# Edge-filter softplus in the convolution: positive part, bias handling and PSUM hand-back redistributed between ScalarE, VectorE and TensorE

A Trainium2 kernel in raw Bass, reviewed for correctness before it was run.

## The reference

~~~python
import numpy as np
import jax
import jax.numpy as jnp
def _softmax(x, axis=-1):
    return jax.nn.softmax(x, axis=axis)
def _gelu(x):
    return jax.nn.gelu(x, approximate=True)
def _silu(x):
    return jax.nn.silu(x)
def _sigmoid(x):
    return jax.nn.sigmoid(x)
def _layernorm(x, axis=-1, eps=1e-05):
    m = jnp.mean(x, axis=axis, keepdims=True)
    v = jnp.var(x, axis=axis, keepdims=True)
    return (x - m) / jnp.sqrt(v + eps)
def _scatter_add(tgt, idx, src, axis=0):
    return tgt.at[idx].add(src)
def _segment_sum(src, seg, n):
    return jax.ops.segment_sum(src, seg, n)
kernel_name = 'mk_gnn_resnorm_d2_gnn_r8_c708e9'
def setup_inputs(seed: int=0):
    np.random.seed(seed)
    _w = jnp.asarray
    def _rec_inputs():
        import jax
        import jax.numpy as jnp
        _gk = jax.random.key(seed)
        x = -0.0003713 + 1 * jax.random.normal(jax.random.fold_in(_gk, 1), (12500, 128), jnp.float32)
        src = jax.random.randint(jax.random.fold_in(_gk, 2), (200000,), 0, 12500, jnp.int32)
        dst = jnp.minimum((12500 * jax.random.uniform(jax.random.fold_in(_gk, 3), (200000,)) ** 2.0).astype(jnp.int32), 99999)
        _o = jnp.argsort(dst, stable=True)
        src = src[_o]
        dst = dst[_o]
        edge_attr3_1x32 = jax.random.uniform(jax.random.fold_in(_gk, 12), (200000, 1, 32), jnp.float32, 0.0, 1)
        edge_type_5 = jax.random.randint(jax.random.fold_in(_gk, 14), (200000,), 0, 5, jnp.int32)
        edge_weight1 = jax.random.uniform(jax.random.fold_in(_gk, 15), (200000, 1), jnp.float32, 0.0, 1)
        return (x, src, dst, edge_attr3_1x32, edge_type_5, edge_weight1)
    x, src, dst, edge_attr3_1x32, edge_type_5, edge_weight1 = _rec_inputs()
    def _L0_gnn_setup():
        import jax, jax.numpy as jnp
        import numpy as np
        N, E, D, T = (12500, 200000, 128, 5)
        EPS = 1e-05
        def _bn(x, gamma, beta):
            mu = jnp.mean(x, axis=0)
            var = jnp.mean((x - mu) ** 2, axis=0)
            return gamma * (x - mu) * jax.lax.rsqrt(var + EPS) + beta
        def _round(x, w, b, gamma, beta, src, dst, etype):
            h = jax.nn.relu(_bn(x, gamma, beta))
            h = jnp.einsum('nd,od->no', h, w) + b
            h3 = h.reshape(N, T, D)
            msg = h3[src, etype]
            return jax.ops.segment_sum(msg, dst, num_segments=N)
        key = jax.random.key(seed)
        ks = jax.random.split(key, 8)
        scale = 1.0 / np.sqrt(D)
        return {'features': jax.random.normal(ks[0], (N, D), dtype=jnp.float32), 'src': jax.random.randint(ks[1], (E,), 0, N, dtype=jnp.int32), 'dst': jax.random.randint(ks[2], (E,), 0, N, dtype=jnp.int32), 'etype': jax.random.randint(ks[3], (E,), 0, T, dtype=jnp.int32), 'w1': jax.random.normal(ks[4], (T * D, D), dtype=jnp.float32) * scale, 'b1': jnp.zeros((T * D,), dtype=jnp.float32), 'g1': jnp.ones((D,), dtype=jnp.float32), 'be1': jnp.zeros((D,), dtype=jnp.float32), 'w2': jax.random.normal(ks[5], (T * D, D), dtype=jnp.float32) * scale, 'b2': jnp.zeros((T * D,), dtype=jnp.float32), 'g2': jnp.ones((D,), dtype=jnp.float32), 'be2': jnp.zeros((D,), dtype=jnp.float32)}
    _L0_gnn_all = _L0_gnn_setup()
    _L0_gnn_in = {k: v for k, v in _L0_gnn_all.items() if k in ('w1', 'b1', 'g1', 'be1', 'w2', 'b2', 'g2', 'be2')}
    del _L0_gnn_all
    def _L1_gnn_setup():
        import jax, jax.numpy as jnp
        import numpy as np
        LOG2 = 0.6931471805599453
        def ssp(x):
            return jax.nn.softplus(x) - LOG2
        N_ATOMS = 12500
        N_PAIRS = 200000
        F_ATOM = 128
        F_FILT = 128
        N_RBF = 32
        key = jax.random.key(seed)
        ks = jax.random.split(key, 12)
        s = lambda k, fan_in, shape: jax.random.normal(k, shape, dtype=jnp.float32) / np.sqrt(fan_in)
        return {'x': jax.random.normal(ks[0], (N_ATOMS, F_ATOM), dtype=jnp.float32), 'pairlist': jax.random.randint(ks[1], (2, N_PAIRS), 0, N_ATOMS), 'f_ij': jax.random.uniform(ks[2], (N_PAIRS, 1, N_RBF), dtype=jnp.float32), 'f_ij_cutoff': jax.random.uniform(ks[3], (N_PAIRS, 1), dtype=jnp.float32), 'W_in': s(ks[4], F_ATOM, (F_ATOM, F_FILT)), 'Wf1': s(ks[5], N_RBF, (N_RBF, F_FILT)), 'bf1': jnp.zeros((F_FILT,), dtype=jnp.float32), 'Wf2': s(ks[6], F_FILT, (F_FILT, F_FILT)), 'bf2': jnp.zeros((F_FILT,), dtype=jnp.float32), 'Wo1': s(ks[7], F_FILT, (F_FILT, F_ATOM)), 'bo1': jnp.zeros((F_ATOM,), dtype=jnp.float32), 'Wo2': s(ks[8], F_ATOM, (F_ATOM, F_ATOM)), 'bo2': jnp.zeros((F_ATOM,), dtype=jnp.float32)}
    _L1_gnn_all = _L1_gnn_setup()
    _L1_gnn_in = {k: v for k, v in _L1_gnn_all.items() if k in ('W_in', 'Wf1', 'bf1', 'Wf2', 'bf2', 'Wo1', 'bo1', 'Wo2', 'bo2')}
    del _L1_gnn_all
    return {'x': x, 'src': src, 'dst': dst, 'edge_attr3_1x32': edge_attr3_1x32, 'edge_type_5': edge_type_5, 'edge_weight1': edge_weight1, 'L0_gnn_w1': _L0_gnn_in['w1'], 'L0_gnn_b1': _L0_gnn_in['b1'], 'L0_gnn_g1': _L0_gnn_in['g1'], 'L0_gnn_be1': _L0_gnn_in['be1'], 'L0_gnn_w2': _L0_gnn_in['w2'], 'L0_gnn_b2': _L0_gnn_in['b2'], 'L0_gnn_g2': _L0_gnn_in['g2'], 'L0_gnn_be2': _L0_gnn_in['be2'], 'L1_gnn_W_in': _L1_gnn_in['W_in'], 'L1_gnn_Wf1': _L1_gnn_in['Wf1'], 'L1_gnn_bf1': _L1_gnn_in['bf1'], 'L1_gnn_Wf2': _L1_gnn_in['Wf2'], 'L1_gnn_bf2': _L1_gnn_in['bf2'], 'L1_gnn_Wo1': _L1_gnn_in['Wo1'], 'L1_gnn_bo1': _L1_gnn_in['bo1'], 'L1_gnn_Wo2': _L1_gnn_in['Wo2'], 'L1_gnn_bo2': _L1_gnn_in['bo2']}
def reference(x, src, dst, edge_attr3_1x32, edge_type_5, edge_weight1, L0_gnn_w1, L0_gnn_b1, L0_gnn_g1, L0_gnn_be1, L0_gnn_w2, L0_gnn_b2, L0_gnn_g2, L0_gnn_be2, L1_gnn_W_in, L1_gnn_Wf1, L1_gnn_bf1, L1_gnn_Wf2, L1_gnn_bf2, L1_gnn_Wo1, L1_gnn_bo1, L1_gnn_Wo2, L1_gnn_bo2):
    import jax
    import jax.numpy as jnp
    def _L0_gnn_ref(features, src, dst, etype, w1, b1, g1, be1, w2, b2, g2, be2):
        import jax, jax.numpy as jnp
        import numpy as np
        N, E, D, T = (12500, 200000, 128, 5)
        EPS = 1e-05
        def _bn(x, gamma, beta):
            mu = jnp.mean(x, axis=0)
            var = jnp.mean((x - mu) ** 2, axis=0)
            return gamma * (x - mu) * jax.lax.rsqrt(var + EPS) + beta
        def _round(x, w, b, gamma, beta, src, dst, etype):
            h = jax.nn.relu(_bn(x, gamma, beta))
            h = jnp.einsum('nd,od->no', h, w) + b
            h3 = h.reshape(N, T, D)
            msg = h3[src, etype]
            return jax.ops.segment_sum(msg, dst, num_segments=N)
        h_new = _round(features, w1, b1, g1, be1, src, dst, etype)
        h_new = _round(h_new, w2, b2, g2, be2, src, dst, etype)
        return h_new + features
    def _L1_gnn_ref(x, pairlist, f_ij, f_ij_cutoff, W_in, Wf1, bf1, Wf2, bf2, Wo1, bo1, Wo2, bo2):
        import jax, jax.numpy as jnp
        import numpy as np
        LOG2 = 0.6931471805599453
        def ssp(x):
            return jax.nn.softplus(x) - LOG2
        N_ATOMS = 12500
        N_PAIRS = 200000
        F_ATOM = 128
        F_FILT = 128
        N_RBF = 32
        idx_i, idx_j = (pairlist[0], pairlist[1])
        h = x @ W_in
        W_ij = ssp(f_ij[:, 0, :] @ Wf1 + bf1) @ Wf2 + bf2
        W_ij = W_ij * f_ij_cutoff
        x_ij = h[idx_j] * W_ij
        out = jax.ops.segment_sum(x_ij, idx_i, num_segments=x.shape[0])
        return ssp(out @ Wo1 + bo1) @ Wo2 + bo2
    edge_index = jnp.stack([src, dst])
    x = _layernorm(x + _L0_gnn_ref(x, src, dst, edge_type_5, L0_gnn_w1, L0_gnn_b1, L0_gnn_g1, L0_gnn_be1, L0_gnn_w2, L0_gnn_b2, L0_gnn_g2, L0_gnn_be2), axis=-1)
    x = _layernorm(x + _L1_gnn_ref(x, edge_index, edge_attr3_1x32, edge_weight1, L1_gnn_W_in, L1_gnn_Wf1, L1_gnn_bf1, L1_gnn_Wf2, L1_gnn_bf2, L1_gnn_Wo1, L1_gnn_bo1, L1_gnn_Wo2, L1_gnn_bo2), axis=-1)
    return x
_drawn_inputs = setup_inputs
def setup_inputs(seed=0):
    import zlib
    import numpy as np
    out = dict(_drawn_inputs(seed))
    spreads = {'L0_gnn_b1': (0.0, 0.1),
     'L0_gnn_g1': (1.0, 0.2),
     'L0_gnn_be1': (0.0, 0.1),
     'L0_gnn_b2': (0.0, 0.1),
     'L0_gnn_g2': (1.0, 0.2),
     'L0_gnn_be2': (0.0, 0.1),
     'L1_gnn_bf1': (0.0, 0.1),
     'L1_gnn_bf2': (0.0, 0.1),
     'L1_gnn_bo1': (0.0, 0.1),
     'L1_gnn_bo2': (0.0, 0.1)}
    factors = {}
    for name, (base, spread) in spreads.items():
        noise = np.random.default_rng([zlib.crc32(name.encode()), seed]).standard_normal(out[name].shape)
        drawn = base * np.exp(spread * noise) if base else spread * noise
        out[name] = jnp.asarray(drawn.astype(out[name].dtype))
    for name, factor in factors.items():
        out[name] = (out[name] * factor).astype(out[name].dtype)
    return out
~~~

## The kernel before

This version passed the check below.

Parts that the change does not touch are left out, as marked.

~~~python
import numpy as np
import concourse.bass as bass
from concourse import mybir
from contextlib import ExitStack
N, E, D, T, RBF = 12500, 200000, 128, 5, 32
EPS = 1e-5
P = 128
TD = T * D
WINDOW = 128
GROUP_TILES = 4
GROUP_EDGES = GROUP_TILES * P
HALF_TILES = 2 * GROUP_TILES
ITER_TILES = 2 * HALF_TILES
COLS_HALF = HALF_TILES * P
ITERS = -(-E // (ITER_TILES * P))
HALVES = 2 * ITERS + 2
TILES = ITERS * ITER_TILES
GATHER_SLOTS = 4
PAIRS = ITERS // 2
MSG_SLOTS = 4
MSG_COLS = 20 * 512
COLS = TILES + GATHER_SLOTS * HALF_TILES
LAST_TILES = -(-E // P) - (TILES - HALF_TILES)
GROUPS = TILES // GROUP_TILES
RANGE_PARTS = GROUPS // GROUP_TILES
BLOCKS = -(-N // P)
NPAD = BLOCKS * P
WIDE = 512
WIDE_STEPS = -(-N // WIDE)
CHUNKS = -(-NPAD // WIDE)
NBUF = CHUNKS * WIDE
X_PARTS = 5
X_COLS = N // X_PARTS
BN_CHUNK = 500
SLOTS = 6
OUT_SLOTS = 8
TRANS_ITERS = BLOCKS // SLOTS
LOOP4Y = (CHUNKS - 1) // 4
LOOP8Y = (CHUNKS - 1) // OUT_SLOTS
STORE_LAG = 5
POOL_CHUNKS = CHUNKS - 6
HIGH = BLOCKS
HOT = GROUP_TILES * HIGH
ROW = D + 16
STEP_SLOTS = 8
HOT_SLOTS = 4
PART_ENDS = (36, 68, ITERS)
PARTS = len(PART_ENDS)
PART_STARTS = (0,) + PART_ENDS[:-1]
FIRST_ITERS, LAST_START = PART_ENDS[0], PART_ENDS[PARTS - 2]
GROUPS_IN = [(end - start) * GROUP_TILES for start, end in zip(PART_STARTS, PART_ENDS)]
STEPS_IN = [g + BLOCKS - 1 for g in GROUPS_IN]
BESIDE = ITERS - FIRST_ITERS - 1
TABLE_ITERS = 10
CHUNKS_IN = CHUNKS - 1
CHUNK_ITERS = ITERS - CHUNKS_IN
RAW_ITERS = (5, 5)
RAW_TILES = max(RAW_ITERS) * ITER_TILES
RAW_TWICE = 2 * 16
TURNED = CHUNKS
RAW_BEFORE = (0, RAW_ITERS[0] * ITER_TILES)
FIRST_STEPS = BESIDE * STEP_SLOTS
STEP_STARTS = [(start - FIRST_ITERS) * STEP_SLOTS for start in PART_ENDS[:-1]] + [FIRST_STEPS]
STEPS = FIRST_STEPS + STEPS_IN[-1]
STEPS_KEPT = [end - start for start, end in zip(STEP_STARTS, STEP_STARTS[1:] + [STEPS])]
STEP_LOOPS = (STEPS_IN[-1] - 2) // STEP_SLOTS
STEP_COLS = STEPS + 7
FAR = 1.0e6
EXP_LN_SET = 6
CONSTANTS = 18
# ... lines 71 to 75 left out
def gnn_program(nc, dram, out):
    f32, bf16, i32, i16, u8 = mybir.dt.float32, mybir.dt.bfloat16, mybir.dt.int32, mybir.dt.int16, mybir.dt.uint8
    ALU, ACT, AX = mybir.AluOpType, mybir.ActivationFunctionType, mybir.AxisListType
    ds = bass.ds
    ctx = ExitStack()
    with ctx:
        def sb(name, shape, dt=f32):
            return ctx.enter_context(nc.sbuf_tensor(name, shape, dt))
        def pb(name, shape):
            return ctx.enter_context(nc.psum_tensor(name, shape, f32))
        def sem(name):
            return ctx.enter_context(nc.semaphore(name))
        table = [nc.dram_tensor(f"messages_{i}", (NPAD, TD), f32).ap() for i in range(2)]
        node_rows = nc.dram_tensor("node_rows", (NPAD, D), f32).ap()
        htable = nc.dram_tensor("h_in", (NBUF, D), f32).ap()
        x1_rows = nc.dram_tensor("x1_rows", (CHUNKS * P, WIDE), f32).ap()
        sorted_rows = nc.dram_tensor("sorted_rows", (TILES * P, ROW), f32).ap()
        dst_rows = nc.dram_tensor("dst_rows", (RANGE_PARTS + 1, 4 * GROUP_EDGES), i16).ap()
        base_dram = nc.dram_tensor("group_base", (RANGE_PARTS, 4), i32).ap()
        span_dram = nc.dram_tensor("group_span", (RANGE_PARTS, 4), i32).ap()
# ... lines 96 to 112 left out
        ones_d = sb("ones_d", [P, P])
        iota_f = sb("iota_f", [P, WIDE])
        part_i = sb("part_i", [P, 1], i32)
        part_f = sb("part_f", [P, 1])
        w_types = [sb(f"w_types_{i}", [P, TD]) for i in range(2)]
        b_types = [sb(f"b_types_{i}", [P, TD]) for i in range(2)]
        gamma = [sb(f"gamma_{i}", [P, 1]) for i in range(2)]
        beta = [sb(f"beta_{i}", [P, 1]) for i in range(2)]
        w_in = sb("w_in", [P, D])
        ident = sb("ident", [P, P])
        wf1 = sb("wf1", [2 * RBF, D])
        bf1 = sb("bf1", [P, 1])
        bf1_below = sb("bf1_below", [P, 1])
        wf2 = sb("wf2", [P, D])
        bias, filter_bias = (sb(name, [1, D]) for name in ("bias", "filter_bias"))
        bias_parts, filter_parts = (sb(name, [1, 3, D], bf16) for name in ("bias_parts", "filter_parts"))
        bias_rows, filter_rows = (sb(name, [3, D], bf16) for name in ("bias_rows", "filter_rows"))
        ones_rows = sb("ones_rows", [3, P], bf16)
        cut_stage = sb("cut_stage", [P, 2, HALF_TILES])
        wo1 = sb("wo1", [P, D])
        bo1 = sb("bo1", [P, 1])
        wo2 = sb("wo2", [P, D])
        src_high = sb("src_high", [P, COLS], bf16)
        earlier = sb("earlier", [P, P], bf16)
        ones_b = sb("ones_b", [P, P], bf16)
# ... lines 138 to 217 left out
        ps_a = [banks[:, 2 * i * WIDE:2 * (i + 1) * WIDE] for i in range(3)]
        ps_b = [banks[:, (4 + i) * WIDE:(5 + i) * WIDE] for i in range(4)]
        ps_z = [ps_a[0][:, j * WIDE:(j + 1) * WIDE] for j in range(2)]
        ps_w = [ps_a[1][:, j * WIDE:(j + 1) * WIDE] for j in range(2)]
        sum_banks = [(ps_b[0], ps_b[1], ps_b[3], ps_a[0][:, WIDE:2 * WIDE]), 2 * (ps_b[3], ps_a[0][:, WIDE:2 * WIDE])]
        ps_sums = [[[bank[:, j * WINDOW:(j + 1) * WINDOW] for j in range(2)] for bank in of_pass] for of_pass in sum_banks]
        lanes = ps_a[2].rearrange("p (j n) -> p j n", j=2)[:, :, 0:HOT]
        ps_extra = ps_b[2]
        ps_node_rows = ps_w
        ps_raw, ps_raw_turned = ps_a[1][:, 0:TD], ps_a[1][:, WIDE + 2 * P:WIDE + 3 * P]
        raw_biased = ps_raw.rearrange("p (t d) -> p t d", t=T)
        ps_raw_sums = [ps_b[2][:, (2 + j) * WINDOW:(3 + j) * WINDOW] for j in range(2)]
        ps_counts = [bank[:, 0:HOT] for bank in ps_b[2:4] + [ps_a[0][:, WIDE:2 * WIDE]]]
        ps_before = [bank[:, 0:HOT] for bank in ps_b[0:2] + [ps_a[0][:, 0:WIDE]]]
        ps_steps = [ps_b[2][:, start:start + n] for start, n in zip(STEP_STARTS[:-1], STEPS_KEPT)] + [ps_b[3][:, 0:STEPS_KEPT[-1]]]
        ps_seg = [ps_b[2][:, 0:P], ps_b[0][:, 0:P], ps_b[1][:, 0:P], ps_w[1][:, 0:P], ps_w[0][:, 0:P]]
        beside_bank = [0, 1, 2, 0]
        ps_h, ps_c = ps_b[0:2], ps_b[2:4]
        ps_mean, ps_hrows, ps_xrows = ps_w[0], ps_w[1], ps_b[2]
        ps_iota = ps_a[0][:, 0:WINDOW]
        ps_step_iota = ps_b[3][:, WIDE - P:WIDE]
        ps_part = ps_b[3][:, WIDE - P - 1:WIDE - P]
        ps_bias = ps_b[2][0:1, 0:D]
        s_range_in, s_edges_in, s_const_in = sem("range_in"), sem("edges_in"), sem("const_in")
        s_x_in = [sem(f"x_in_{i}") for i in range(X_PARTS)]
        s_iota, s_setup = sem("iota_made"), sem("setup_step")
        s_range_out, s_range_back = sem("range_and_short_rows_stored"), sem("range_back")
        s_parts_in, s_bias_split, s_bias_passed = sem("bias_rows_in"), sem("bias_split"), sem("first_bias_through_second_filter")
        s_bn, s_bn_sd = [sem(f"bn_step_{i}") for i in range(2)], sem("bn_sd")
        s_h_ready = [sem(f"h_ready_{i}") for i in range(2)]
        s_mm_done = [sem(f"transform_done_{i}") for i in range(2)]
        s_row_ready = [sem(f"rows_ready_{i}") for i in range(2)]
        s_row_out = [sem(f"rows_out_{q}") for q in range(SLOTS)]
        s_clear = sem("acc_cleared")
        s_gather = [[sem(f"gathered_{h}_{j}") for j in range(2)] for h in range(GATHER_SLOTS)]
        s_onehot = [sem(f"onehot_ready_{i}") for i in range(2)]
        s_agg = [sem(f"agg_ready_{i}") for i in range(2)]
        s_acc = [sem(f"acc_done_{i}") for i in range(2)]
        s_xoh = [sem(f"extra_onehot_{i}") for i in range(3)]
        s_xagg = [sem(f"extra_agg_{i}") for i in range(3)]
# ... lines 258 to 293 left out
        SUMS = 8
        AHEAD = 3
        def scattered(uses):
            return uses * (16 * HALF_TILES)
        RANGE_LINKS = 14
# ... lines 299 to 322 left out
        def _(sp):
# ... lines 324 to 327 left out
            for t, name in ((gamma[0], "g1"), (beta[0], "be1"), (w_types[0], "w1T"), (gamma[1], "g2"),
                            (beta[1], "be2"), (w_types[1], "w2T"), (w_in, "W_in"), (wf2, "Wf2"),
                            (bias, "bo2"), (filter_bias, "bf2"), (wo1, "Wo1"), (bo1, "bo1"), (wo2, "Wo2")):
                sp.dma_start(t[:, :], dram[name]).then_inc(s_const_in, 16)
            for j in range(2):
                sp.dma_start(wf1[j * RBF:(j + 1) * RBF, :], dram["Wf1"]).then_inc(s_const_in, 16)
            sp.dma_start(bf1[:, :], dram["bf1"].rearrange("o d -> d o")).then_inc(s_const_in, 16)
            for t, name, n in ((b_types[0], "b1", TD), (b_types[1], "b2", TD)):
                sp.dma_start(t[:, :], dram[name].broadcast_to([P, n])).then_inc(s_const_in, 16)
# ... lines 337 to 346 left out
            for rnd in range(2):
                def store_messages(n, q):
                    sp.wait_ge(s_row_ready[rnd], n + (1 + SLOT3))
                    sp.dma_start(table[rnd][ds(n * P, P), :], out_rows[:, q, :]).then_inc(s_row_out[q], 16)
                with sp.Fori(0, TRANS_ITERS) as r:
                    for q in range(SLOTS):
                        store_messages(r * SLOTS + q, q)
                for n in range(TRANS_ITERS * SLOTS, BLOCKS):
                    store_messages(n, n % SLOTS)
                for q in range(SLOTS):
                    sp.wait_ge(s_row_out[q], rows_out(rnd, q))
                if rnd == 0:
                    sp.wait_ge(s_bias_split, 11)
                    for rows, parts in ((bias_rows, bias_parts), (filter_rows, filter_parts)):
                        for i in range(3):
                            sp.dma_start(rows[i:i + 1, :], parts[0:1, i, :]).then_inc(s_parts_in, 16)
                    for m in range(CHUNKS):
                        store_nodes(TURNED + m, m, y_row_stage)
            def load_attributes(h, half):
                sp.dma_start(f_sb[:, h, :], dram["attr"][ds(half * (2 * RBF), 2 * RBF), :]).then_inc(s_f_in[h], 16)
            def load_ends(h, half):
                sp.dma_start(dst_bc[:, h, :], dst_flat[0:1, ds(half * COLS_HALF, COLS_HALF)].broadcast_to([P, COLS_HALF])
                             ).then_inc(s_edge_in[h], 16)
            sp.wait_ge(s_range_out, 64)
            def load_x(m):
# ... lines 372 to 500 left out
        def _(pool):
# ... lines 502 to 515 left out
            def gather_raw(p):
                for t in range(RAW_ITERS[p] * ITER_TILES):
# ... lines 518 to 522 left out
                    ).then_inc(s_raw_in, 16)
            pool.wait_ge(s_setup, RANGE_LINKS)
            nc.gpsimd.dma_start(base_dram, range_i[:, 0, :]).then_inc(s_range_out, 16)
            nc.gpsimd.dma_start(span_dram, range_i[:, 1, :]).then_inc(s_range_out, 16)
# ... lines 527 to 544 left out
            gather_raw(0)
            pool.wait_ge(s_setup, RANGE_LINKS + 2)
            nc.gpsimd.memset(buf_a[:, 6 * WIDE:NBUF], 0.0).then_inc(s_clear, 1)
            for rnd in range(2):
# ... lines 549 to 587 left out
        def _(act):
# ... lines 589 to 593 left out
            for rnd in range(2):
                feat = buf_x if rnd == 0 else buf_a
                act.wait_ge(s_bn[rnd], N // BN_CHUNK + 1)
                nc.scalar.activation(bn_tmp[:, 0:1], bn_mv[:, 1:2], ACT.Sqrt, bias=eps_col[:, 0:1]).then_inc(s_bn_sd, 1)
                act.wait_ge(s_bn[rnd], N // BN_CHUNK + 5)
                def normalised(n, j):
                    act.wait_ge(s_mm_done[rnd], n + 1)
                    nc.scalar.activation(h_stage[:, j % 2, :], feat[:, ds(n * P, P)], ACT.Relu,
                                         bias=bn_shift[:, 0:1], scale=bn_scale[:, 0:1]).then_inc(s_h_ready[rnd], 1)
                with act.Fori(0, TRANS_ITERS) as r:
                    for j in range(SLOTS):
# ... lines 605 to 607 left out
                for t in range(RAW_ITERS[rnd] * ITER_TILES):
# ... lines 609 to 612 left out
                    nc.scalar.activation(h_stage[:, t % 2, :], ps_raw_turned, ACT.Relu,
                                         bias=bn_shift[:, 0:1], scale=bn_scale[:, 0:1]).then_inc(s_raw_h, 1)
                for m in range(CHUNKS * (1 - rnd)):
                    cols = min(4, BLOCKS - 4 * m) * P
# ... lines 617 to 630 left out
            def deviation(m):
                sum_squares(m, squares)
                nc.scalar.activation(sd, square_sum, ACT.Sqrt, scale=1.0 / D, bias=eps_col[:, 0:1]).then_inc(s_sd, 1)
            def last_deviation(m):
                sum_squares(m, soft_halves[1][:, 0, :])
                nc.scalar.activation(sd, square_sum, ACT.Ln, scale=1.0 / D, bias=eps_col[:, 0:1]).then_inc(s_sq, 1)
                act.wait_ge(s_sq, CHUNKS * 4 + 1)
                nc.scalar.activation(sd, sd, ACT.Exp, scale=0.5).then_inc(s_sd, 1)
            for m in turns(act, 0, CHUNKS_IN):
                deviation(m)
            def softplus_magnitudes(k):
                for j in range(2):
                    act.wait_ge(s_z, k * 2 + (j + 1))
                    act.wait_ge(s_soft, k * 2 + (j + 1))
                    nc.scalar.activation(abs_z[:, j, :], ps_z[j], ACT.Abs, bias=bf1[:, 0:1]).then_inc(s_act, 1)
            def softplus_logs(k):
                for j in range(2):
                    act.wait_ge(s_act, k * 6 + (2 + j))
                    nc.scalar.activation(abs_z[:, j, :], abs_z[:, j, :], ACT.Exp, scale=-1.0).then_inc(s_act, 1)
                for j in range(2):
                    act.wait_ge(s_act, k * 6 + (4 + j))
                    nc.scalar.activation(abs_z[:, j, :], abs_z[:, j, :], ACT.Ln, bias=half_col[:, 0:1],
                                         scale=0.5).then_inc(s_act, 1)
            def convolution_step(r):
                for h in range(2):
                    k, slot = r * 2 + h, r % 2 * 2 + h
                    act.wait_ge(s_cut, k + 4)
                    if r >= 2:
                        act.wait_ge(s_scat[slot], scattered(r // 2))
                    for j in range(2):
                        act.wait_ge(s_hexp, k * 2 + (j + 1))
                        for t in range(GROUP_TILES):
                            i = j * GROUP_TILES + t
# ... lines 664 to 675 left out
            def out_softplus(m, s):
                act.wait_ge(s_fz, m + (1 + SLOT2))
                act.wait_ge(s_fact, m * 4 + 1)
                nc.scalar.activation(abs_z[:, s, :], ps_z[s], ACT.Abs, bias=bo1[:, 0:1]).then_inc(s_fact, 1)
                act.wait_ge(s_fsoft, m + 1)
                nc.scalar.activation(relu_z[:, s, :], ps_z[s], ACT.Relu, bias=bo1[:, 0:1]).then_inc(s_fact, 1)
                act.wait_ge(s_fact, m * 4 + 2)
                nc.scalar.activation(abs_z[:, s, :], abs_z[:, s, :], ACT.Exp, scale=-1.0).then_inc(s_fact, 1)
                act.wait_ge(s_fact, m * 4 + 4)
                nc.scalar.activation(log_z[:, s, :], abs_z[:, s, :], ACT.Ln, bias=half_col[:, 0:1],
                                     scale=0.5).then_inc(s_fact, 1)
            def inverse_deviation(steps, q, chunks):
                act.wait_ge(s_ln_mv, steps * 4 + 4 * chunks)
                act.sem_inc(s_ln_turn, 1)
                rows = slice(q * 4, (q + chunks) * 4)
                nc.scalar.activation(ln_log[:, rows], ln_mv[:, rows, 1], ACT.Ln, bias=eps_col[:, 0:1]).then_inc(s_ln, 1)
                act.wait_ge(s_ln, steps + 1)
                act.sem_inc(s_ln_turn, 1)
# ... lines 694 to 707 left out
        def _(dve):
# ... lines 709 to 728 left out
            link(nc.vector.tensor_scalar(limits[:, 0:1], limits[:, 2:3], float(WIDE), float(-WIDE * (CHUNK_ITERS - 1)),
                                         ALU.mult, ALU.add))
            link(nc.vector.tensor_scalar(limits[:, 1:2], limits[:, 2:3], float(N), float((CHUNKS_IN - 1) * WIDE - WINDOW),
                                         ALU.mult, ALU.add))
            link(nc.vector.tensor_scalar(off_f[:, 0, :], range_i[:, 0, :], limits[:, 0:1], float(N), ALU.is_lt, ALU.mult))
            link(nc.vector.tensor_scalar(off_f[:, 1, :], range_i[:, 0, :], limits[:, 1:2], float(N), ALU.is_gt, ALU.mult))
            link(nc.vector.tensor_tensor(off_f[:, 0, :], off_f[:, 0, :], off_f[:, 1, :], ALU.max))
            link(nc.vector.tensor_tensor(range_i[:, 1, :], range_f[:, 1, :], off_f[:, 0, :], ALU.max))
            link(nc.vector.memset(eps_col[:, :], EPS))
            def set_up():
                begin_chain(s_setup, RANGE_LINKS + 1)
                dve.wait_ge(s_edges_in, 64)
                link(nc.vector.scalar_tensor_tensor(out=msg_idx[:, :], in0=src_idx[:, :], scalar=float(T), in1=type_tiles,
                                                    op0=ALU.mult, op1=ALU.add))
                dve.wait_ge(s_range_back, 48)
                link(nc.vector.tensor_tensor(dst_local[:, 0:TILES].rearrange("p (g t) -> p g t", t=GROUP_TILES),
                                             dst_tiles[:, 0:TILES].rearrange("p (g t) -> p g t", t=GROUP_TILES),
                                             base_bc[:, :].unsqueeze(2).broadcast_to([P, GROUPS, GROUP_TILES]),
                                             ALU.subtract))
                link(nc.vector.tensor_scalar(src_split, src_idx[:, :], 7, None, ALU.arith_shift_right))
                link(nc.vector.tensor_copy(src_high[:, :], src_split))
                full, rest = divmod(E, P)
                if rest:
                    link(nc.vector.memset(dst_local[rest:P, full:full + 1], -1.0))
                link(nc.vector.memset(dst_local[:, -(-E // P):COLS], -1.0))
                link(nc.vector.tensor_reduce(flag_f[:, :], span_bc[:, :], AX.X, ALU.max))
                link(nc.vector.tensor_scalar(flag_i[:, :], flag_f[:, :], float(WINDOW), None, ALU.is_ge))
                link(nc.vector.memset(half_col[:, :], 0.5))
                link(nc.vector.tensor_scalar(bf1_below[:, :], bf1[:, :], -1.0, None, ALU.mult))
                link(nc.vector.memset(zero_col[:, :], 0.0))
                link(nc.vector.memset(ones_d[:, :], 1.0 / D))
                link(nc.vector.memset(ones_rows[:, :], 1.0))
                link(nc.vector.memset(ones_b[:, :], 1.0))
                link(nc.vector.tensor_scalar(earlier[:, :], iota_f[:, 0:P], part_f[:, 0:1], None, ALU.is_gt))
                link(nc.vector.tensor_scalar(beyond_blocks[:, :], part_f[:, :], float(BLOCKS), float(2 * STEPS),
                                             ALU.is_ge, ALU.mult))
                link(nc.vector.memset(first_place[:, :, :], 0.0))
                link(nc.vector.memset(base_row[0:1, GROUPS:GROUPS + 4], 0))
                link(nc.vector.scalar_tensor_tensor(out=raw_type, in0=src_idx[:, 0:RAW_TILES], scalar=float(-T),
                                                    in1=msg_idx[:, 0:RAW_TILES], op0=ALU.mult, op1=ALU.add))
                for t in range(T):
                    for masks, types in zip(raw_masks, (raw_type[:, 0:masks_apart], raw_type[:, masks_apart:RAW_TILES])):
                        link(nc.vector.tensor_scalar(masks[:, :, t], types, float(t), None, ALU.is_equal))
                begin_chain(s_bias_split)
                dve.wait_ge(s_bias_passed, 1)
                link(nc.vector.tensor_tensor(filter_bias[:, :], filter_bias[:, :], ps_bias, ALU.add))
                for rest, parts in ((bias[:, :], bias_parts), (filter_bias[:, :], filter_parts)):
                    for i in range(3):
                        link(nc.vector.tensor_copy(parts[0:1, i, :], rest))
                        if i < 2:
                            link(nc.vector.tensor_tensor(rest, rest, parts[0:1, i, :], ALU.subtract))
                return nc.vector.value_load(flag_i[0:1, 0:1], min_val=0, max_val=1)
            def node_stats(rnd, feat, c):
                nc.vector.bn_stats(bn_raw[rnd][:, ds(c, 1), :].rearrange("p o s -> p (o s)"),
                                   feat[:, ds(c * BN_CHUNK, BN_CHUNK)]).then_inc(s_bn[rnd], 1)
            def batch_norm(rnd):
                begin_chain(s_bn[rnd], N // BN_CHUNK)
                dve.wait_ge(s_bn[rnd], N // BN_CHUNK)
# ... lines 787 to 789 left out
                link(nc.vector.reciprocal(bn_tmp[:, 1:2], bn_tmp[:, 0:1]))
                link(nc.vector.tensor_tensor(bn_scale[:, :], gamma[rnd][:, :], bn_tmp[:, 1:2], ALU.mult))
                link(nc.vector.tensor_tensor(bn_tmp[:, 1:2], bn_scale[:, :], bn_mv[:, 0:1], ALU.mult))
                link(nc.vector.tensor_tensor(bn_shift[:, :], beta[rnd][:, :], bn_tmp[:, 1:2], ALU.subtract))
                if rnd == 1:
# ... lines 795 to 832 left out
            def pick_places(k, h):
                dve.wait_ge(s_paired, k + 1)
                dve.wait_ge(s_placed, k + SLOT2)
                nc.vector.tensor_tensor(picked, lanes, high_hot[:, h, :, :], ALU.mult).then_inc(s_picked, 1)
            def pass_lanes(k, h):
                dve.wait_ge(s_picked, k + 1)
# ... lines 839 to 944 left out
            def scale_rows(m):
# ... lines 946 to 953 left out
                nc.vector.tensor_tensor(h_rows.rearrange(blocks, b=4), ps_hrows.rearrange(blocks, b=4), by_row,
                                        ALU.mult).then_inc(s_hrow, 1)
                dve.wait_ge(s_x1out, m * 16 + 16)
                nc.vector.tensor_tensor(x1_stage.rearrange(blocks, b=4), ps_xrows.rearrange(blocks, b=4), by_row,
                                        ALU.mult).then_inc(s_x1, 1)
                nc.vector.tensor_copy(buf_x[:, ds(m * WIDE, WIDE)], zero_col[:, :].broadcast_to([P, WIDE])).then_inc(s_zeroed, 1)
            def last_y():
# ... lines 961 to 988 left out
            def pick_raw(p, t):
# ... lines 990 to 994 left out
                nc.vector.tensor_tensor(raw_picked, raw_biased, mask.unsqueeze(2).broadcast_to([P, T, D]),
                                        ALU.mult).then_inc(s_raw_picked, 1)
            def message_raw(p, t):
                dve.wait_ge(s_raw_picked, RAW_BEFORE[p] + t + 1)
# ... lines 999 to 1167 left out
            flag = set_up()
            for q in range(SLOTS):
                dve.wait_ge(s_row_out[q], rows_out(0, q))
            round_pass(0)
            dve.wait_ge(s_acc[0], GROUPS - 1 - 4 * RAW_ITERS[0] + SUMS)
            node_stats(1, buf_a, CHUNKS_IN)
            batch_norm(1)
            message_rows(1)
            first_places()
            round_pass(1)
            def soft_half(k, h):
                for j in range(2):
                    dve.wait_ge(s_act, k * 6 + (6 + j))
                    nc.vector.scalar_tensor_tensor(out=soft_halves[h][:, j, :], in0=ps_z[j], scalar=bf1_below[:, 0:1],
                                                   in1=abs_z[:, j, :], op0=ALU.max, op1=ALU.add).then_inc(s_soft, 1)
            def spread_half(it, h):
                dve.wait_ge(s_edge_in[h], it * 16 + 16)
                for j in range(2):
                    nc.vector.tensor_tensor(spread[:, h, j * WIDE:(j + 1) * WIDE], dst_bc[:, h, j * WIDE:(j + 1) * WIDE],
                                            ps_part.broadcast_to([P, WIDE]), ALU.is_equal).then_inc(s_spread, 1)
            def stage_cutoff(it, h):
                nc.vector.tensor_copy(cut_stage[:, h, :],
                                      cutoff[:, ds(it * ITER_TILES + h * HALF_TILES, HALF_TILES)]).then_inc(s_cut, 1)
            def spread_beyond(r, h):
                with dve.Fori(0, 2) as j:
                    g = r * 4 + 2 * h + j
                    dst = dst_bc[:, h, ds(j * WIDE, WIDE)]
# ... lines 1195 to 1199 left out
                    nc.vector.scalar_tensor_tensor(out=x_dst, in0=dst, scalar=float(WINDOW), in1=x_onehot[:, 0, :],
                                                   op0=ALU.is_ge, op1=ALU.mult)
                    nc.vector.drain()
                    nc.vector.tensor_scalar(x_dst, x_dst, -1.0, None, ALU.add)
# ... lines 1204 to 1229 left out
            def message_half(k, slot):
                for j in range(2):
                    rows = msg_halves[slot][:, j * GROUP_TILES:(j + 1) * GROUP_TILES, 0:D]
                    dve.wait_ge(s_hcopy, k * 2 + (j + 1 + SLOT2))
                    dve.wait_ge(s_w, k * 2 + (j + 1))
                    nc.vector.tensor_tensor(rows, ps_w[j].rearrange("p (t n) -> p t n", n=D), rows,
                                            ALU.mult).then_inc(s_msg, 1)
            def convolution_step(r, u, uses, beyond, adding=False):
                for h in range(2):
# ... lines 1239 to 1366 left out
        def _(pe):
# ... lines 1368 to 1372 left out
            for s in [s_hout, s_x1out] + s_row_out + s_fin_out:
                pe.sem_inc(s, 16)
            for s in (s_yc, s_sd, s_rsd, s_rows, s_x1, s_hrow, s_soft, s_fsoft, s_msg, s_hcopy,
                      s_fz, s_fo, s_fy, s_added, s_placed, s_placed_out):
                pe.sem_inc(s, SLOT2)
            for s in (s_act, s_fact, s_xagg[2], s_count, s_cut):
                pe.sem_inc(s, 1)
            pe.sem_inc(s_seg, STEP_SLOTS)
            def turn_nodes(n, m, feat):
                blocks = range(4 * m, min(4 * m + 4, BLOCKS))
                if n >= 2:
                    pe.wait_ge(s_node_staged, n - 1)
                for b in blocks:
                    last = nc.tensor.transpose(ps_node_rows[n % 2][:, (b % 4) * P:(b % 4 + 1) * P], feat[:, b * P:(b + 1) * P],
                                               ident[:, :])
                last.then_inc(s_node_turned, 1)
            pe.wait_ge(s_setup, 3)
            for m in range(CHUNKS):
                last_column = min(4 * m * P + WIDE, N) - 1
                pe.wait_ge(s_x_in[last_column // X_COLS], 16)
                turn_nodes(m, m, buf_x)
            pe.wait_ge(s_const_in, CONSTANTS * 16)
            nc.tensor.matmul(ps_bias, bf1[:, :], wf2[:, :], start=True, stop=True).then_inc(s_bias_passed, 1)
            def transform(rnd):
                def transform_block(n, j):
                    pe.wait_ge(s_h_ready[rnd], n + 1)
                    pe.wait_ge(s_row_ready[rnd], n + 1)
                    if rnd == 1 and j in (0, 2):
                        pe.wait_ge(s_first, 2 if j == 0 else 2 * PARTS)
                    nc.tensor.matmul(ps_a[j % 3][:, 0:WIDE], h_stage[:, j % 2, :], w_types[rnd][:, 0:WIDE],
                                     start=True, stop=True)
                    nc.tensor.matmul(ps_a[j % 3][:, WIDE:TD], h_stage[:, j % 2, :], w_types[rnd][:, WIDE:TD],
                                     start=True, stop=True).then_inc(s_mm_done[rnd], 1)
                with pe.Fori(0, TRANS_ITERS) as r:
                    for j in range(SLOTS):
# ... lines 1408 to 1410 left out
            def turn_raw(p, t):
                n = RAW_BEFORE[p] + t
                pe.wait_ge(s_raw_in, 16 * (RAW_BEFORE[p] + RAW_ITERS[p] * ITER_TILES))
                if n:
                    pe.wait_ge(s_raw_h, n)
                    pe.wait_ge(s_raw_picked, n)
                nc.tensor.transpose(ps_raw_turned, raw_rows[p][:, t, :], ident[:, :]).then_inc(s_raw_turned, 1)
            def transform_raw(p, t):
                pe.wait_ge(s_raw_h, RAW_BEFORE[p] + t + 1)
                nc.tensor.matmul(ps_raw[:, 0:WIDE], h_stage[:, t % 2, :], w_types[p][:, 0:WIDE], start=True, stop=True)
                nc.tensor.matmul(ps_raw[:, WIDE:TD], h_stage[:, t % 2, :], w_types[p][:, WIDE:TD],
                                 start=True, stop=True).then_inc(s_raw_mm, 1)
            def sum_raw(p, half):
# ... lines 1424 to 1512 left out
            def count_round(beyond):
# ... lines 1514 to 1530 left out
                for i in range(PARTS):
                    nc.tensor.matmul(ps_counts[i], ones_b[:, :], lane_counts[:, i, :], start=True, stop=True)
                    nc.tensor.matmul(ps_before[i], earlier[:, :], lane_counts[:, i, :], start=True, stop=True
                                     ).then_inc(s_closed, 1)
            def rank_beyond():
                raw_beyond(1)
                round_loop(1, RAW_ITERS[1], ITERS, True)
                with pe.Fori(0, CHUNKS_IN) as m:
                    mean(m)
                    rows(m)
            def rank_round():
                round_loop(1, RAW_ITERS[1], CHUNK_ITERS, False)
                for r2 in turns(pe, CHUNK_ITERS // 2, PAIRS):
                    for u in range(2):
                        aggregate(1, r2, u, 0, False, lambda: mean(r2 * 2 + (u - CHUNK_ITERS)))
                        aggregate(1, r2, u, 1, False, lambda: rows(r2 * 2 + (u - CHUNK_ITERS)))
            for rnd in range(2):
                transform(rnd)
                if rnd == 0:
                    pe.wait_ge(s_setup, RANGE_LINKS + 30)
                    pe.wait_ge(s_parts_in, 96)
                    flag = nc.tensor.value_load(flag_i[0:1, 0:1], min_val=0, max_val=1)
                with pe.If(flag > 0):
                    if rnd == 0:
                        count_round(True)
                    else:
                        rank_beyond()
                with pe.Else():
                    if rnd == 0:
                        count_round(False)
                    else:
                        rank_round()
            mean(CHUNKS_IN)
            def filter_in(k, h, f_count):
                pe.wait_ge(s_f_in[h], f_count)
                pe.wait_ge(s_soft, k * 2 + SLOT2)
                for part in range(2):
                    cols = slice(part * WIDE // 2, (part + 1) * WIDE // 2)
                    for j in range(2):
                        rows = slice(j * RBF, (j + 1) * RBF)
                        last = nc.tensor.matmul(ps_z[j][:, cols], wf1[rows, :], f_sb[rows, h, cols], start=True, stop=True)
                        if part:
                            last.then_inc(s_z, 1)
            pe.wait_ge(s_placed, 2 * ITERS + SLOT2)
            filter_in(0, 0, 16)
            rows(CHUNKS_IN)
            def sum_segment(k, q, bank, added=None):
                pe.wait_ge(s_step_hot, k + 1)
                if added is not None:
                    pe.wait_ge(s_added, added)
                for t in range(GROUP_TILES):
                    last = nc.tensor.matmul(ps_seg[bank], rows_in[:, q, t, 0:D], step_hot[q % HOT_SLOTS][:, t, :],
                                            start=(t == 0), stop=(t == GROUP_TILES - 1))
                last.then_inc(s_seg, 1)
            def beyond_block(k, j, b):
# ... lines 1586 to 1588 left out
                for t in range(GROUP_TILES):
                    tile = slice(t * P, (t + 1) * P)
                    last = nc.tensor.matmul(ps_h[j][:, tile], x_onehot[:, 0, tile], x_h, start=False, stop=False)
                last.then_inc(s_xagg[2], 1)
            def filter_rows_of(k, h):
                for j in range(2):
# ... lines 1595 to 1597 left out
                    nc.tensor.matmul(ps_w[j], ones_rows[:, :], filter_rows[:, :].unsqueeze(1).broadcast_to([3, 4, D]),
                                     start=True, stop=False)
                    pe.wait_ge(s_soft, k * 2 + (j + 1 + SLOT2))
                    for t in range(GROUP_TILES):
                        tile = slice(t * P, (t + 1) * P)
                        last = nc.tensor.matmul(ps_w[j][:, tile], soft_halves[h][:, j, tile], wf2[:, :],
                                                start=False, stop=(t == GROUP_TILES - 1))
                    last.then_inc(s_w, 1)
            def convolution_step(r, beyond, adding):
                for h in range(2):
# ... lines 1608 to 1659 left out
            def out_z(m, s):
                pe.wait_ge(s_fsoft, m + 1)
                nc.tensor.matmul(ps_z[s], wo1[:, :], buf_x[:, ds(m * WIDE, WIDE)], start=True, stop=True).then_inc(s_fz, 1)
            def out_rows_sum(m, s):
                pe.wait_ge(s_fy, m + 1)
# ... lines 1665 to 1681 left out
def kernel(**inputs):
# ... lines 1683 to 1710 left out
    dram = {n: nc.dram_tensor(f"in_{n}", a.shape, mybir.dt.from_np(a.dtype), kind="ExternalInput").ap()
            for n, a in arrays.items()}
    out = nc.dram_tensor("out", (NBUF, D), mybir.dt.float32, kind="ExternalOutput").ap()
# ... lines 1714 to 1717 left out
~~~

## The change

The filter network needs softplus(z + bf1) − ln 2 for every edge. The earlier form took max(z, −bf1) on VectorE straight from PSUM and folded bf1·Wf2 into the second filter bias. This version has ScalarE write relu(z + bf1) into `soft_halves` beside the Abs, so VectorE only adds two SBUF operands. The folded bias, its matmul and its semaphore go away, and TensorE may refill `ps_z` as soon as ScalarE has read it.

~~~diff
--- before.py
+++ after.py
@@ -121,9 +121,8 @@
         w_in = sb("w_in", [P, D])
         ident = sb("ident", [P, P])
         wf1 = sb("wf1", [2 * RBF, D])
         bf1 = sb("bf1", [P, 1])
-        bf1_below = sb("bf1_below", [P, 1])
         wf2 = sb("wf2", [P, D])
         bias, filter_bias = (sb(name, [1, D]) for name in ("bias", "filter_bias"))
         bias_parts, filter_parts = (sb(name, [1, 3, D], bf16) for name in ("bias_parts", "filter_parts"))
         bias_rows, filter_rows = (sb(name, [3, D], bf16) for name in ("bias_rows", "filter_rows"))
@@ -236,14 +235,13 @@
         ps_mean, ps_hrows, ps_xrows = ps_w[0], ps_w[1], ps_b[2]
         ps_iota = ps_a[0][:, 0:WINDOW]
         ps_step_iota = ps_b[3][:, WIDE - P:WIDE]
         ps_part = ps_b[3][:, WIDE - P - 1:WIDE - P]
-        ps_bias = ps_b[2][0:1, 0:D]
         s_range_in, s_edges_in, s_const_in = sem("range_in"), sem("edges_in"), sem("const_in")
         s_x_in = [sem(f"x_in_{i}") for i in range(X_PARTS)]
         s_iota, s_setup = sem("iota_made"), sem("setup_step")
         s_range_out, s_range_back = sem("range_and_short_rows_stored"), sem("range_back")
-        s_parts_in, s_bias_split, s_bias_passed = sem("bias_rows_in"), sem("bias_split"), sem("first_bias_through_second_filter")
+        s_parts_in, s_bias_split = sem("bias_rows_in"), sem("bias_split")
         s_bn, s_bn_sd = [sem(f"bn_step_{i}") for i in range(2)], sem("bn_sd")
         s_h_ready = [sem(f"h_ready_{i}") for i in range(2)]
         s_mm_done = [sem(f"transform_done_{i}") for i in range(2)]
         s_row_ready = [sem(f"rows_ready_{i}") for i in range(2)]
@@ -355,9 +353,9 @@
                     store_messages(n, n % SLOTS)
                 for q in range(SLOTS):
                     sp.wait_ge(s_row_out[q], rows_out(rnd, q))
                 if rnd == 0:
-                    sp.wait_ge(s_bias_split, 11)
+                    sp.wait_ge(s_bias_split, 10)
                     for rows, parts in ((bias_rows, bias_parts), (filter_rows, filter_parts)):
                         for i in range(3):
                             sp.dma_start(rows[i:i + 1, :], parts[0:1, i, :]).then_inc(s_parts_in, 16)
                     for m in range(CHUNKS):
@@ -642,14 +640,17 @@
                 for j in range(2):
                     act.wait_ge(s_z, k * 2 + (j + 1))
                     act.wait_ge(s_soft, k * 2 + (j + 1))
                     nc.scalar.activation(abs_z[:, j, :], ps_z[j], ACT.Abs, bias=bf1[:, 0:1]).then_inc(s_act, 1)
+                    if k >= 2:
+                        act.wait_ge(s_w, k * 2 + (j - 3))
+                    nc.scalar.activation(soft_halves[k % 2][:, j, :], ps_z[j], ACT.Relu, bias=bf1[:, 0:1]).then_inc(s_act, 1)
             def softplus_logs(k):
                 for j in range(2):
-                    act.wait_ge(s_act, k * 6 + (2 + j))
+                    act.wait_ge(s_act, k * 8 + (2 + 2 * j))
                     nc.scalar.activation(abs_z[:, j, :], abs_z[:, j, :], ACT.Exp, scale=-1.0).then_inc(s_act, 1)
                 for j in range(2):
-                    act.wait_ge(s_act, k * 6 + (4 + j))
+                    act.wait_ge(s_act, k * 8 + (6 + j))
                     nc.scalar.activation(abs_z[:, j, :], abs_z[:, j, :], ACT.Ln, bias=half_col[:, 0:1],
                                          scale=0.5).then_inc(s_act, 1)
             def convolution_step(r):
                 for h in range(2):
@@ -753,9 +754,8 @@
                 link(nc.vector.memset(dst_local[:, -(-E // P):COLS], -1.0))
                 link(nc.vector.tensor_reduce(flag_f[:, :], span_bc[:, :], AX.X, ALU.max))
                 link(nc.vector.tensor_scalar(flag_i[:, :], flag_f[:, :], float(WINDOW), None, ALU.is_ge))
                 link(nc.vector.memset(half_col[:, :], 0.5))
-                link(nc.vector.tensor_scalar(bf1_below[:, :], bf1[:, :], -1.0, None, ALU.mult))
                 link(nc.vector.memset(zero_col[:, :], 0.0))
                 link(nc.vector.memset(ones_d[:, :], 1.0 / D))
                 link(nc.vector.memset(ones_rows[:, :], 1.0))
                 link(nc.vector.memset(ones_b[:, :], 1.0))
@@ -769,10 +769,8 @@
                 for t in range(T):
                     for masks, types in zip(raw_masks, (raw_type[:, 0:masks_apart], raw_type[:, masks_apart:RAW_TILES])):
                         link(nc.vector.tensor_scalar(masks[:, :, t], types, float(t), None, ALU.is_equal))
                 begin_chain(s_bias_split)
-                dve.wait_ge(s_bias_passed, 1)
-                link(nc.vector.tensor_tensor(filter_bias[:, :], filter_bias[:, :], ps_bias, ALU.add))
                 for rest, parts in ((bias[:, :], bias_parts), (filter_bias[:, :], filter_parts)):
                     for i in range(3):
                         link(nc.vector.tensor_copy(parts[0:1, i, :], rest))
                         if i < 2:
@@ -1176,11 +1174,10 @@
             first_places()
             round_pass(1)
             def soft_half(k, h):
                 for j in range(2):
-                    dve.wait_ge(s_act, k * 6 + (6 + j))
-                    nc.vector.scalar_tensor_tensor(out=soft_halves[h][:, j, :], in0=ps_z[j], scalar=bf1_below[:, 0:1],
-                                                   in1=abs_z[:, j, :], op0=ALU.max, op1=ALU.add).then_inc(s_soft, 1)
+                    dve.wait_ge(s_act, k * 8 + (8 + j))
+                    nc.vector.tensor_tensor(soft_halves[h][:, j, :], soft_halves[h][:, j, :], abs_z[:, j, :], ALU.add).then_inc(s_soft, 1)
             def spread_half(it, h):
                 dve.wait_ge(s_edge_in[h], it * 16 + 16)
                 for j in range(2):
                     nc.vector.tensor_tensor(spread[:, h, j * WIDE:(j + 1) * WIDE], dst_bc[:, h, j * WIDE:(j + 1) * WIDE],
@@ -1391,9 +1388,8 @@
                 last_column = min(4 * m * P + WIDE, N) - 1
                 pe.wait_ge(s_x_in[last_column // X_COLS], 16)
                 turn_nodes(m, m, buf_x)
             pe.wait_ge(s_const_in, CONSTANTS * 16)
-            nc.tensor.matmul(ps_bias, bf1[:, :], wf2[:, :], start=True, stop=True).then_inc(s_bias_passed, 1)
             def transform(rnd):
                 def transform_block(n, j):
                     pe.wait_ge(s_h_ready[rnd], n + 1)
                     pe.wait_ge(s_row_ready[rnd], n + 1)
@@ -1546,9 +1542,9 @@
                         aggregate(1, r2, u, 1, False, lambda: rows(r2 * 2 + (u - CHUNK_ITERS)))
             for rnd in range(2):
                 transform(rnd)
                 if rnd == 0:
-                    pe.wait_ge(s_setup, RANGE_LINKS + 30)
+                    pe.wait_ge(s_setup, RANGE_LINKS + 29)
                     pe.wait_ge(s_parts_in, 96)
                     flag = nc.tensor.value_load(flag_i[0:1, 0:1], min_val=0, max_val=1)
                 with pe.If(flag > 0):
                     if rnd == 0:
@@ -1562,9 +1558,10 @@
                         rank_round()
             mean(CHUNKS_IN)
             def filter_in(k, h, f_count):
                 pe.wait_ge(s_f_in[h], f_count)
-                pe.wait_ge(s_soft, k * 2 + SLOT2)
+                if not isinstance(k, int) or k:
+                    pe.wait_ge(s_act, k * 8 - 3)
                 for part in range(2):
                     cols = slice(part * WIDE // 2, (part + 1) * WIDE // 2)
                     for j in range(2):
                         rows = slice(j * RBF, (j + 1) * RBF)
~~~

## The check

The check is the build for the chip, then a run in the instruction-level simulator with its race detector on. The run must end, and the outputs must be finite and agree with the reference within bounds. The ways it can end:

A. it passes
B. a data race: two accesses to the same memory (SBUF, PSUM or DRAM) that nothing orders, a PSUM bank conflict among them
C. a semaphore race: a wait that different increments can meet, or an increment or clear that is not ordered with a wait and can change what the wait sees
D. deadlock or hang: instructions wait on each other for ever, whether the build finds the cycle, the simulator stops, or the run times out
E. NaN or inf turns up in an output or on the way
F. wrong values: finite, but they differ from the reference by more than the check allows
G. a read of memory that was never written or still holds another tile's data, or an access out of bounds
H. the build refuses the kernel: no space, an operand or instruction that the hardware rules do not allow, or a check of the builder such as low-precision accumulation
I. the chip stops the program with an error

## The review, before the run

**`s_act` counts.** TensorE seeds `s_act` with 1, and ScalarE adds 8 per half. For half k the values after each instruction are:
- abs0 8k+2, relu0 8k+3, abs1 8k+4, relu1 8k+5
- exp0 8k+6, exp1 8k+7, ln0 8k+8, ln1 8k+9

Exp waits `k * 8 + (2 + 2 * j)`, which is abs j. Ln waits `k * 8 + (6 + j)`, which is exp j. `soft_half` waits `k * 8 + (8 + j)`, which is ln j; both relus come earlier in the same in-order stream. All match. The seed is ordered before ScalarE's first increment through `s_z`.

**`ps_z` (banks 0 and 1).** TensorE writes it, and now only ScalarE reads it. `pe.wait_ge(s_act, k * 8 - 3)` equals 8(k−1)+5, the second relu of the previous half, so both banks have been read. For k = 0 the old wait was already met by the seed, so skipping it loses nothing. After the loop, `out_z` follows the last `filter_rows_of`. That waits on `s_soft`, hence on ln, hence on relu, of its own half only; a later half's reads of `ps_z` would need an order of their own before `out_z`.

**`soft_halves` reuse.** ScalarE now writes it, VectorE updates it in place, and TensorE reads it. `s_w` is not seeded, so filter rows (k−2, j) complete at 2(k−2)+j+1 = 2k+j−3. This is exactly `k * 2 + (j - 3)`. That read also follows VectorE's update through `s_soft`. The list index `k % 2` agrees with k = 2r + h. `r % 2 * 2 + h` already picks from the list `s_scat`, so r is a Python integer on ScalarE.

**`last_deviation` scratch.** It also uses `soft_halves[1][:, 0, :]`. It is ScalarE's own write, and `act.wait_ge(s_sq, CHUNKS * 4 + 1)` sees it complete. It should precede `softplus_magnitudes(1)`; the call itself is not shown.

**`abs_z`.** Abs still waits `s_soft >= 2k+j+1`, so VectorE has finished with it.

**Deadlock.** relu(k) needs filter rows k−2. TensorE primes only `filter_in(0)`, and each step issues the next half's `filter_in`, which waits for the relus of the half before it, and then filter rows, so those rows come right after `filter_in(k)`. They need soft(k−2) and the messages of k−3, which are earlier work on VectorE and ScalarE. No cycle appears.

**Setup counts.** The chain in `set_up` starts at RANGE_LINKS+1. With the `bf1_below` link gone it has 9 links through `half_col`, 10 from `zero_col` to `raw_type`, and 10 masks. E mod 128 = 64, so the conditional memset is among the first 9. The total is RANGE_LINKS+29, as TensorE now waits. `s_bias_split` gets 2 × (3 copies + 2 subtractions) = 10, as SP waits.

**Constants without `s_bias_passed`.** VectorE reads `bias` and `filter_bias`, which SP loads under `s_const_in`. The passing version read `bf1` in `set_up` before that wait. All 18 loads share one semaphore, so a wait on it that makes `bf1` safe needs the full 288 and covers the others. TensorE's wait for `CONSTANTS * 16` before `transform` passes the same order on through `s_mm_done`.

**Numerics.** relu(v) + ln(0.5 + 0.5·exp(−|v|)) = softplus(v) − ln 2 with v = z + bf1. `filter_bias` is now plain bf2, as the reference wants. Relu already runs with Abs, Exp and Ln in `out_softplus`, so the activation set holds it.

**Least trust.** `filter_in` no longer waits for VectorE. Any PSUM or SBUF reuse between `filter_in(k+1)` and `filter_rows_of(k)` that leaned on the old `s_soft` wait would now be unordered. An example is a `sum_segment` call with `added=None`. The visible helpers carry their own waits, and `filter_rows_of(k)` regains the same knowledge.

The second doubt is whether `soft_halves[0]` shares memory with something VectorE still uses when ScalarE first writes it. TensorE's wait on `s_placed` before `filter_in(0)` covers the round passes; the allocation is not shown. A leftover wait on an old `s_act` or `s_setup` total in unseen lines is a smaller risk.

Chances: A 79%, B 9%, C 1%, D 4%, E 1%, F 2%, G 1%, H 2%, I 1%.

Forecast: A.

## The result

The version passed the check. It also gave the right result on a Trainium2 chip.

## Which parts matter

Each of these was run through the same check:

- the change without its part at lines 240 to 245 (from `ps_bias = ps_b[2][0:1, 0:D]`) of the kernel before: passed the check
- the change without its part at lines 359 to 651 (from `sp.wait_ge(s_bias_split, 11)`) of the kernel before: deadlocked ("DeadlockException: Deadlock detected! / simulate(): machine quiescent with 7 timeline(s) still parked — deadlock: /   core 0 I-11770: parked on SemWait { wait: SyncWait { sync_type: semaphore, id: 140, ant_name: Some("agg_ready_0"), wait_mode: sem_ge_imm, wait_value: Some(1), wait_reg: None }, receive_overhead_ns: 8 }")

## Why

**The run with a part left out.** Restoring the old lines 359 to 651 undoes two things together: SP's wait becomes `sp.wait_ge(s_bias_split, 11)` again, and ScalarE's softplus goes back to six increments per half. That run deadlocked.

In code order, VectorE's `set_up` ends with the `s_bias_split` chain. With the change it has two constants times (three copies + two subtractions) = 10 links, because the link that added `ps_bias` is gone. SP reaches its wait after the first round's message stores. It then waits for an 11th increment that VectorE never issues, so it never starts the six loads of `bias_rows` and `filter_rows`.

TensorE, after `transform(0)`, stands at `pe.wait_ge(s_parts_in, 96)`, which is 6 × 16. It cannot enter the first pass. The tool names a wait on `agg_ready_0`, the semaphore `s_agg[0]` of pass 0. That fits TensorE never starting that pass, though the lines that raise and await it are left out above.

This hang comes before the convolution, so the run does not test the ScalarE lines alone. By counting, six increments per half would fail as well: the seed 1 plus 6 gives 7, while `soft_half(0)` waits for 8 (not run).

**The unused declarations.** Keeping `ps_bias` and `s_bias_passed` passed. Nothing uses them once the matmul, the wait and the link that added `ps_bias` are gone.

**`s_act`.** TensorE seeds it with 1 and ScalarE adds 8 per half. After abs0, relu0, abs1, relu1, exp0, exp1, ln0, ln1 it stands at 8k+2 up to 8k+9. The waits `k * 8 + (2 + 2 * j)`, `k * 8 + (6 + j)` and `k * 8 + (8 + j)` meet abs j, exp j and ln j.

**`ps_z`.** TensorE refills it for half k after `pe.wait_ge(s_act, k * 8 - 3)`. That is 8(k−1)+5, the second Relu of the half before, and in the printed convolution lines ScalarE is now the only reader. A value one lower would let the refill overlap that Relu's read (not run).

**`soft_halves`.** ScalarE now writes a buffer that TensorE read two halves earlier. `act.wait_ge(s_w, k * 2 + (j - 3))` asks for exactly the filter matmuls of half k−2, group j. The printed seeding lines give `s_w` nothing. VectorE adds in place after ln j, and TensorE reads after `s_soft`. Whether some other wait already implied the `s_w` order is not shown (not run without it).

**`s_setup`.** The chain starts at RANGE_LINKS+1. Without `bf1_below`, `set_up` has 9 links through `half_col`, 9 from `zero_col` to `raw_type`, and 10 masks, 28 in all. That ends at RANGE_LINKS+29, the value TensorE now waits for. Leaving 30 would have parked TensorE if nothing else raises `s_setup` (not run).

**Constants.** VectorE lost its wait on `s_bias_passed` yet still reads `bias` and `filter_bias`. The passing run shows that the race detector accepts this. No printed line shows which wait gives the order; the kernel before already read `bf1` in `set_up` ahead of that wait.

**Numerics.** With v = z + bf1, relu(v) + ln(0.5 + 0.5·exp(−|v|)) is softplus(v) − ln 2. The old max(z, −bf1) equals relu(v) − bf1, and bf1·Wf2 in the filter bias made that up. Both went together. Removing only one would have shifted the filter values (not run).

## On a chip

On the chip it matters whether Relu is in the activation set that is active beside Abs, Exp and Ln, since there a function missing from the active set gives a wrong result without an error, unless a table load is put before it, as the compiler back end normally does. That rests on the Trainium skill's "ScalarE: Activation LUTs", which also says cheap functions such as relu are in every set; the reported chip run, which gave the right result, agrees.

## The review in hindsight

The forecast A was right. The deciding step was the table of `s_act` values from 8k+2 to 8k+9, set against every printed wait, together with `k * 8 - 3` read as the second Relu of the previous half and `s_w` found unseeded.

The `s_bias_split` count of 10 was also worked out correctly, and the run that kept SP's old wait deadlocked.

One count is wrong. The review says "10 from `zero_col` to `raw_type`", but those lines hold 9 links. With its own start at RANGE_LINKS+1, its figures 9 + 10 + 10 would end at RANGE_LINKS+30, yet it reports "The total is RANGE_LINKS+29". The total is right, but the listed steps do not lead to it. Writing the links out one by one gives 28 and closes the sum. An arithmetic slip of one is the size of error that decides such a wait.

## What to carry to other kernels

When an instruction is removed from a counted chain, recount the chain and find every engine that waits on its total: here SP's old 11 against 10 increments stalled a load, then TensorE, and the tool named a different semaphore. When an extra instruction joins a per-trip counter, tabulate the counter after each instruction and check every wait against the table. When a write moves to another engine, look for the wait that gives that engine the order with the buffer's earlier readers.
